# A change to a kernel

A Trainium2 kernel in raw Bass. Each change is traced through the code before it is run; then its result is given, and at the end why.

## The inputs

The reference program's inputs, by name, type and shape:

~~~text
L0_attn_hidden_states: float32 [8, 256, 256]
L0_attn_Wq: float32 [2048, 256]
L0_attn_Wk: float32 [8192, 256]
L0_attn_Wv: float32 [8192, 256]
L0_attn_conv_q: float32 [2048, 4]
L0_attn_conv_k: float32 [8192, 4]
L0_attn_conv_v: float32 [8192, 4]
L0_attn_Wf1: float32 [128, 256]
L0_attn_Wf2: float32 [2048, 128]
L0_attn_Wb: float32 [64, 256]
L0_attn_A_log: float32 [16]
L0_attn_dt_bias: float32 [2048]
L0_attn_Wg1: float32 [128, 256]
L0_attn_bg1: float32 [128]
L0_attn_Wg2: float32 [2048, 128]
L0_attn_bg2: float32 [2048]
L0_attn_onorm_w: float32 [128]
L0_attn_Wo: float32 [256, 2048]
L0_ffn_SU_ug: float32 [256]
L0_ffn_SU_dp: float32 [1024]
L0_ffn_Wscale_ug: float32 [2048]
L0_ffn_Wscale_dp: float32 [256]
L0_ffn_W_up: float32 [1024, 256]
L0_ffn_W_gate: float32 [1024, 256]
L0_ffn_W_down: float32 [256, 1024]
~~~

## The kernel

This version passes the check below. Parts that the changes do not touch are left out, as marked.

~~~python
from contextlib import ExitStack
import numpy as np
import concourse.bass as bass
from concourse import mybir
F32 = mybir.dt.float32
U32 = mybir.dt.uint32
ALU = mybir.AluOpType
ACT = mybir.ActivationFunctionType
P = 128
T = 256
D = 256
R = 4
# ... lines 13 to 18 stand in the diff
         (1, 30), (1, 31), (1, 32), (1, 33), (1, 34), (1, 35), (1, 36), (1, 37), (1, 1), (1, 2),
         (1, 4), (1, 5), (1, 7), (1, 8), (1, 10), (1, 11), (1, 13), (1, 14), (1, 16), (1, 17))
# ... lines 21 to 27 stand in the diff
    c = np.zeros((P, C_END), np.float32)
    r = np.arange(P)
    c[:, C_ID:C_ID + P] = np.eye(P)
    c[:, C_ONE:C_ONE + P] = 1.0
    had = np.array([[(-1.0) ** bin(i & j).count("1") for j in range(P)] for i in range(P)])
    c[:, C_HAD:C_HAD + P] = had
    c[:, C_RESET:C_RESET + 512] = (np.arange(512) % 32 != 0)[None]
    c[:, C_BD:C_BD + 32] = (r[:, None] // 32) == (np.arange(32)[None] // 8)
    ts, m = r % 8, (r % 32) // 8
    def mask(tokens, ok):
        out = np.zeros((P, 4, 5, len(tokens)), np.float32)
# ... lines 39 to 43 left out
    c[:, C_M0:C_M1] = mask((1, 3, 5, 7), lambda t, j: ts == t - 1)
    c[:, C_M1:C_M2] = mask((2, 3, 6, 7), lambda t, j: ts // 2 == t // 2 - 1)
    c[:, C_M2:C_SMALL] = mask((4, 5, 6, 7), lambda t, j: ts < 4)
    c[:, C_SMALL] = 1e-5
# ... lines 48 to 53 stand in the diff
    return c
class Stream:
    def __init__(self, e):
        self.e, self.stood = e, {}
    def wait_ge(self, sem, n):
        if n > self.stood.get(sem.name, 0):
            self.stood[sem.name] = n
            self.e.wait_ge(sem, n)
class Tiles:
    pass
def nth(s, per, j):
    return max(0, s * per + j + 1)
def every(s, per):
    return max(0, (s + 1) * per)
def build(nc, x, out, wkq, wv, wo, vec, wf1, wg1, wb, bg1, wu, wd, fvec, wsd, cst, B, H):
    NT = B * T // 512
    NS = NT * H
# ... lines 71 to 73 left out
    with ctx:
        def sem(name):
            return ctx.enter_context(nc.semaphore(name))
        def dram(name, shape):
            return nc.dram_tensor(name, shape, F32, kind="Internal").ap()
        x1_d = dram("x1_d", [TOK, D])
        x2_d = dram("x2_d", [TOK, D])
        xnT_d = dram("xnT_d", [NT, P, 2, 512])
        fg_d = dram("fg_d", [NT, P, 2, 512])
        beta_d = dram("beta_d", [TOK, H * R])
        wuh_d = dram("wuh_d", [P, 2, 2 * INTER])
        wdh_d = dram("wdh_d", [P, 8, D])
# ... lines 86 to 94 stand in the diff
        d_cst = sem("d_cst")
        s_phase = sem("s_phase")
        def by_tile(a):
            return a.rearrange("(n j p) d -> n p j d", j=4, p=P)
        def ffn_tiles(first):
# ... lines 100 to 102 left out
            def sb(name, shape):
                return tctx.enter_context(nc.sbuf_tensor(f"{name}{tag}", shape, F32))
# ... lines 105 to 114 left out
            f.xt = sb("xt", [P, 2, 4, D])
            f.xn = sb("xn", [P, 4, D])
            f.wuh = sb("wuh", [P, 2, 2 * INTER])
            f.wdh = sb("wdh", [P, 8, D])
            f.xT = sb("xT", [P, 2, 512])
            f.gs = sb("gs", [P, 2, 512])
            f.x1 = sb("x1", [P, 2, 4, D])
            f.hh = sb("hh", [P, 8, 512])
            if first:
                f.wut = sb("wut", [P, 2, 2 * INTER])
                f.wdt = sb("wdt", [P, 8, D])
                f.wsb = sb("wsb", [P, D])
# ... lines 127 to 135 left out
            f.d_wd, f.d_fv, f.d_low = (sem(f"d_{n}{tag}") for n in ("wd", "fv", "low"))
            f.d_wu, f.d_x, f.d_o, f.d_p = ([sem(f"d_{n}{tag}{i}") for i in range(2)] for n in ("wu", "x", "o", "p"))
            f.d_fold = sem(f"d_fold{tag}")
            f.s_s1, f.s_fly, f.s_mm, f.s_act, f.s_vec = (sem(f"s_{n}{tag}") for n in ("s1", "fly", "mm", "act", "vec"))
            f.s_ln, f.s_sd = ([sem(f"s_{n}{tag}{i}") for i in range(2)] for n in ("ln", "sd"))
# ... lines 141 to 170 left out
        def ffn_sync(e, f):
            w = Stream(e)
            r = Tiles()
            def load():
# ... lines 175 to 184 left out
                if NU:
                    w.wait_ge(a_k, every(NS - 1, 5))
# ... lines 187 to 193 left out
            def store(n):
# ... lines 195 to 197 left out
                e.dma_start(f.dst[n], f.x1[:, n % 2]).then_inc(f.d_o[n % 2], 16)
# ... lines 199 to 214 left out
        def ffn_sync_first(e, f, preload):
            w = Stream(e)
            r = ffn_sync(e, f)
            if f.first:
# ... lines 219 to 225 left out
                e.dma_start(cs[:, :], cst[:, 0:C_HAD]).then_inc(d_cst, 16)
# ... lines 227 to 244 left out
        def ffn_tensor(e, f):
            w = Stream(e)
            def mm(o, l, r, start, stop):
                return e.matmul(o, l, r, start=start, stop=stop, skip_group_check=True)
            def bank_for(*use):
                i = f.place[use]
                if f.prev[i] is not None:
                    w.wait_ge(*f.emptied[f.prev[i]])
                elif i < f.cut:
                    w.wait_ge(a_E, every(NS - 1, 8))
                    w.wait_ge(v_Pd, every(NS - 1, 16))
                return bank[f.at[i]]
# ... lines 257 to 267 left out
            def turn(what, n, count):
# ... lines 269 to 330 left out
        def ffn_scalar(e, f):
# ... lines 332 to 336 left out
            def deviation(n, count):
                w.wait_ge(d_cst, 16)
                w.wait_ge(f.s_ln[count], nth(n, 4, 1))
                e.activation(f.sd[:, 0:4], f.mv[:, :, 1], ACT.Sqrt, bias=eps_c).then_inc(f.s_sd[count], 1)
# ... lines 341 to 345 left out
            def fold_up(n):
                w.wait_ge(f.d_fv, 16)
                w.wait_ge(f.s_fly, 2 * n + 2)
                for a in range(2):
                    e.activation(f.wuh[:, a, 512 * n:512 * n + 512], full("wu", a, n)[:, :], ACT.Copy,
                                 scale=sug[:, a:a + 1]).then_inc(f.s_act, 1)
            def gate(n, k):
# ... lines 353 to 355 left out
                e.activation(f.gs[:, k % 2, :], full("gate", n, k)[:, :], ACT.Silu,
                             scale=f.s1[:, 8 + k:9 + k]).then_inc(f.s_act, 1)
            def low(n):
# ... lines 359 to 364 left out
                e.activation(f.fg[:, n % 2, 1, :], full("g", n, 0)[:, :], ACT.Identity,
                             bias=f.b1[:, 0:1]).then_inc(f.s_act, 1)
# ... lines 367 to 396 left out
        def ffn_vector(e, f):
# ... lines 398 to 402 left out
            def scales():
                w.wait_ge(f.d_fv, 16)
                e.scalar_tensor_tensor(out=f.s1[:, 0:8], in0=wsu, scalar=1.0 / 16, in1=sdp, op0=MUL, op1=MUL).then_inc(f.s_s1, 1)
                e.tensor_scalar(f.s1[:, 8:16], wsg, 1.0 / 16, None, MUL).then_inc(f.s_s1, 1)
            def fly_up(n):
                w.wait_ge(f.d_wu[n // 2], 32 if n < 2 else 16)
                c = slice(512 * n, 512 * n + 512)
                e.tensor_tensor(f.wut[:, 0, c], f.wuh[:, 0, c], f.wuh[:, 1, c], ADD).then_inc(f.s_fly, 1)
                e.tensor_tensor(f.wut[:, 1, c], f.wuh[:, 0, c], f.wuh[:, 1, c], SUB).then_inc(f.s_fly, 1)
            def fly_down(i, src, dst):
# ... lines 413 to 416 left out
                e.tensor_tensor(d4[:, :, 0], s4[:, :, 0], s4[:, :, 1], ADD).then_inc(f.s_fly, 1)
                e.tensor_tensor(d4[:, :, 1], s4[:, :, 0], s4[:, :, 1], SUB).then_inc(f.s_fly, 1)
            def fold_down():
                for a in range(8):
                    e.scalar_tensor_tensor(out=f.wdh[:, a, :], in0=full("wd", a, 0)[:, 0:D], scalar=1.0 / 64,
                                           in1=f.wsb[:, :], op0=MUL, op1=MUL).then_inc(f.s_vec, 1)
# ... lines 423 to 439 left out
            def up(n, k):
# ... lines 441 to 450 left out
                e.scalar_tensor_tensor(out=f.hh[:, k, :], in0=o[:, :], scalar=f.s1[:, k:k + 1],
                                       in1=f.gs[:, k % 2, :], op0=MUL, op1=MUL).then_inc(f.s_vec, 1)
            def down(n, j):
                if n >= 2:
                    w.wait_ge(f.d_o[n % 2], 16 * (n // 2))
                e.tensor_tensor(f.x1[:, n % 2, j, :], full("down", n, j)[:, 0:D], f.xt[:, n % 2, j, :],
                                ADD).then_inc(f.s_vec, 1)
# ... lines 458 to 506 left out
        def sb(name, shape):
            return tctx.enter_context(nc.sbuf_tensor(name, shape, F32))
# ... lines 509 to 513 left out
        rn = sb("rn", [P, 2, 512])
# ... lines 515 to 519 left out
        X = sb("X", [P, 4, 16, 5, 8])
        X0 = sb("X0", [P, 16, 60])
        KQ = sb("KQ", [P, 2, 64, 5, 8])
# ... lines 523 to 525 left out
        hon = sb("hon", [P, 1])
        sq = sb("sq", [P, 512])
        kdec = sb("kdec", [P, 4, P])
        Pd = sb("Pd", [P, 16, 5, 8])
        V = sb("V", [P, 2, 16, P])
        kexp = sb("kexp", [P, 2, 16, P])
        kdT = sb("kdT", [P, 2, 16, P])
        qn = sb("qn", [P, 2, 512])
        E = sb("E", [P, 2, 16, 3, 32])
# ... lines 535 to 540 left out
        kn = sb("kn", [P, R, 8])
# ... lines 542 to 544 left out
        sg = sb("sg", [P, 2, 512])
        egl = sb("egl", [P, 3, 16])
        Ztf = sb("Ztf", [P, 16, P])
        Zc = sb("Zc", [P, 16, 64])
        Ztc = sb("Ztc", [P, 16, 32])
        Ys = sb("Ys", [P, 8, 32])
        Rs = sb("Rs", [P, 2, P])
# ... lines 552 to 557 stand in the diff
        cw = vc[:, 0:H * 4 * NBLK]
        dtb = vc[:, H * 36:H * 37]
        bg2 = vc[:, H * 37:H * 38]
        alog = vc[:, H * 38:H * 39]
        onw = vc[:, H * 39:H * 39 + 1]
        x1 = sb("x1m", [P, 2, 4, D])
# ... lines 564 to 566 left out
        d_vc, d_fd, d_fe = (sem(f"d_{n}") for n in ("vc", "fd", "fe"))
        d_wk, d_wv, d_wo, d_xn = ([sem(f"d_{n}{i}") for i in range(2)] for n in ("wk", "wv", "wo", "xn"))
        d_lb, d_x1, d_x2 = ([sem(f"d_{n}{i}") for i in range(2)] for n in ("lb", "xr", "xs"))
        s_posa, s_zero = sem("s_posa"), sem("s_zero")
        p_k, p_v, p_gate, p_decay, p_norm = (sem(f"p_{n}") for n in ("k", "v", "gate", "decay", "norm"))
        p_turn, p_prod, p_vt = (sem(f"p_{n}") for n in ("turn", "prod", "vt"))
# ... lines 573 to 586 stand in the diff
            for p in range(-1, NS + 3):
                for what, j, back, s_emptied, per, place in order:
                    if 0 <= p - back < NS:
                        before[what, j, p - back] = k % count, latest[k % count]
                        latest[k % count] = s_emptied, nth(p - back, per, place)
                        k += 1
            return before
# ... lines 594 to 600 stand in the diff
            ("vturn", 3, 2, a_vt, 4, 3), ("turn", 1, 1, a_kdT, 4, 1), ("k", 0, -1, v_ck, 15, 2),
            ("k", 1, -1, v_ck, 15, 5), ("turn", 2, 1, a_kdT, 4, 2),
        ], 2)
        acc_use = turns([
            ("k", 2, 0, a_k, 5, 2), ("v", 0, 1, a_v, 4, 0), ("v", 1, 1, a_v, 4, 1),
            ("k", 3, 0, a_k, 5, 3), ("k", 4, 0, a_k, 5, 4), ("v", 2, 1, a_v, 4, 2),
            ("v", 3, 1, a_v, 4, 3), ("k", 0, -1, a_k, 5, 0), ("k", 1, -1, a_k, 5, 1),
# ... lines 608 to 610 left out
        def delta_sync(e, ffn):
# ... lines 612 to 620 left out
            def load_wo(s):
                w.wait_ge(p_out, every(s - 2, 2))
                e.dma_start(WO[:, s % 2, :], wo[s % H]).then_inc(d_wo[s % 2], 16)
# ... lines 624 to 640 left out
            def load_x1(n):
                w.wait_ge(d_x2[n % 2], 16 * (n // 2))
                e.dma_start(x1[:, n % 2], by_tile(x1_d)[n]).then_inc(d_x1[n % 2], 16)
# ... lines 644 to 664 left out
            for p in range(-1, NS + 3):
                s = p - 3
                if 0 <= s < NS:
# ... lines 668 to 670 left out
                    if h == H - 1:
                        w.wait_ge(v_out, every(s, 2))
                        e.dma_start(by_tile(x2_d)[n], x1[:, n % 2]).then_inc(d_x2[n % 2], 16)
# ... lines 674 to 701 left out
        def delta_tensor(e, ffn):
# ... lines 703 to 710 left out
            def mm(o, l, r, start=True, stop=True):
                return e.matmul(o, l, r, start=start, stop=stop, skip_group_check=True)
            def bank_for(what, j, s):
                i, emptied = bank_use[what, j, s]
                if emptied:
                    w.wait_ge(*emptied)
                return bank[i]
            def keys(xx):
                return xx[:, 0:R, :].rearrange("p i t -> p (i t)")
            def project_k(s, b):
# ... lines 721 to 725 left out
                o = bank_for("k", b, s)
                mm(o[:, :], WK[:, s % 2, b * P:(b + 1) * P], xnT[:, n % 2, 0, :], True, False)
                mm(o[:, :], WK[:, s % 2, (5 + b) * P:(6 + b) * P], xnT[:, n % 2, 1, :], False, True).then_inc(p_k, 1)
            def project_v(s, b):
# ... lines 730 to 734 left out
                o = bank_for("v", b, s)
                mm(o[:, :], WV[:, s % 2, b * P:(b + 1) * P], xnT[:, n % 2, 0, :], True, False)
                mm(o[:, :], WV[:, s % 2, (4 + b) * P:(5 + b) * P], xnT[:, n % 2, 1, :], False, True).then_inc(p_v, 1)
            def gate(s):
# ... lines 739 to 743 left out
                o = bank_for("gate", 0, s)
                mm(o[:, :], WV[:, s % 2, 8 * P:9 * P], fg[:, 1, :]).then_inc(p_gate, 1)
            def decay(s):
# ... lines 747 to 750 left out
                w.wait_ge(d_fd, 16 * (n + 1))
                o = bank_for("decay", 0, s)
                mm(o[:, :], WK[:, s % 2, 10 * P:11 * P], fg[:, 0, :]).then_inc(p_decay, 1)
            def total(s):
                if not 0 <= s < NS:
# ... lines 756 to 762 stand in the diff
                o = bank_for("vturn", q, s)
                w.wait_ge(a_v, every(s, 4))
                for c in range(4):
                    ins = e.transpose(o[:, P * c:P * c + P], V[:, s % 2, 4 * q + c, :], ident)
                ins.then_inc(p_vt, 1)
            def turn(s, q):
                if not 0 <= s < NS:
                    return
                o = bank_for("turn", q, s)
# ... lines 772 to 775 left out
            def products(s, q, l):
                if not 0 <= s < NS:
                    return
                if l == 0:
                    w.wait_ge(v_Pd, nth(s, 16, 4 * q - 1))
                    w.wait_ge(a_E, nth(s, 8, 2 * q - 1))
                    w.wait_ge(g_X0, nth(s, 4, q))
                else:
                    w.wait_ge(v_X, nth(s, 16, 4 * q + l - 1))
                for ii in range(4):
                    gb = 4 * ii
                    o3 = bank[3][:, 120 * ii:120 * ii + 120].rearrange("p (g c) -> p g c", g=3)
                    for g in range(4):
                        o = bank[2][half(g), 100 * ii:100 * ii + 100]
                        xg = X[:, max(l - 1, 0), gb + g]
                        if l == 0:
                            ins = mm(o[:, 0:60], X0[:, gb + g, 0:32], X0[:, gb + g, :])
                        elif l == 1:
                            ins = mm(o[:, 60:80], keys(xg),
                                     xg.rearrange("p i (a c b) -> p (i a) c b", a=2, c=2)[:, :, 1, :])
                        elif l == 2:
                            ins = mm(o[:, 80:100], keys(xg), xg[:, :, 4:8])
                    for p in range(2):
                        if l == 3:
                            ins = mm(o3[64 * p:64 * p + 32, 2 * p, :], keys(X[:, 2, gb + 2 * p]),
                                     X[:, 2, gb + 2 * p + 1].rearrange("p i t -> p (i t)"))
# ... lines 802 to 805 left out
            def first(s, hb):
# ... lines 807 to 810 left out
                w.wait_ge(a_E, every(s, 8))
# ... lines 812 to 831 left out
            def third(s, hb):
# ... lines 833 to 835 left out
                for c in range(8):
                    u = 8 * hb + c
                    ins = mm(bank[4][64:128, 64 * c:64 * c + 64], E[0:64, s % 2, u, 1:3].rearrange("p g c -> p (g c)"),
                             Zc[0:64, u, :])
                ins.then_inc(p_inv[2], 1)
            def fourth(s, hb):
# ... lines 842 to 844 left out
                for c in range(8):
                    u = 8 * hb + c
                    ins = mm(bank[4][0:64, 64 * c:64 * c + 64], Y4[64:128, c, :], Ztf[64:128, u, 64:128])
                ins.then_inc(p_inv[3], 1)
            def rhs(s, hb, c):
# ... lines 850 to 855 left out
                else:
                    w.wait_ge(v_S, nth(s, 12, 2 * (c - 2) + hb))
                mm(bank[5 + hb][:, 0:P], kexp[:, s % 2, u, :], S[:, hb, c % 2, :]).then_inc(p_rhs, 1)
            def solve(s, hb, c):
# ... lines 860 to 864 left out
                else:
                    w.wait_ge(v_Rs, nth(s, 14, 2 * (c - 1) + hb))
                mm(bank[5 + hb][:, P:2 * P], Ztf[:, 8 * hb + c, :], Rs[:, hb, :]).then_inc(p_sol, 1)
            def update(s, hb, c):
                if not 0 <= s < NS:
                    return
                u = 8 * hb + c
                if c == 0:
# ... lines 873 to 879 stand in the diff
                o = bank[7][:, 32 * u:32 * u + 32]
                ins = mm(o, Us[:, hb, :], At[:, s % 2, u, :], True, c == 0)
                if c:
                    ins = mm(o, S[:, hb, c % 2, :], qn[:, s % 2, 32 * u:32 * u + 32], False, True)
                ins.then_inc(p_o, 1)
            def mean_square(s):
                if not 0 <= s < NS:
# ... lines 887 to 898 stand in the diff
                    ins = mm(b[:, D * j:D * j + D], o2[:, t0:t0 + P], WO[:, s % 2, :])
                ins.then_inc(p_out, 1)
            w.wait_ge(d_cst, 16)
            for p in range(-1, NS + 3):
# ... lines 903 to 907 left out
                turn(p - 2, 3)
# ... lines 909 to 1023 left out
        def delta_scalar(e, ffn):
# ... lines 1025 to 1032 left out
            def act(o, i, f, bias=0.0, scale=1.0):
                if f == ACT.Copy:
                    return e.activation(o, i, f, scale=scale)
                return e.activation(o, i, f, bias=bias, scale=scale)
# ... lines 1037 to 1041 left out
            def tap_k(s, b):
                if not 0 <= s < NS:
                    return
                w.wait_ge(p_k, nth(s, 5, b))
                c0 = ((s % H) * NBLK + b) * 4
                act(acc_for("k", b, s), bank[bank_use["k", b, s][0]][:, :], ACT.Copy,
                    scale=cw[:, c0 + 3:c0 + 4]).then_inc(a_tapk, 1)
            def tap_v(s, b):
# ... lines 1050 to 1053 left out
                act(acc_for("v", b, s), bank[bank_use["v", b, s][0]][:, :], ACT.Copy,
                    scale=cw[:, c0 + 3:c0 + 4]).then_inc(a_tapv, 1)
            def silu_k(s, b):
# ... lines 1057 to 1061 left out
                w.wait_ge(v_qn, every(s - 2, 1))
                w.wait_ge(v_ck, nth(s, 15, 3 * b + 2))
                av = acc[:, acc_use["k", b, s][0], :].rearrange("p (g t) -> p g t", t=8)
                act(KQ[:, s % 2, :, b, :], av, ACT.Silu).then_inc(a_k, 1)
            def silu_v(s, b):
                if not 0 <= s < NS:
                    return
                w.wait_ge(v_Rs, every(s - 2, 14))
                w.wait_ge(v_cv, nth(s, 12, 3 * b + 2))
                av = acc[:, acc_use["v", b, s][0], :].rearrange("p (g t) -> p g t", t=8)
                dst = V[:, s % 2].rearrange("p u (g i t) -> p (u g) i t", g=4, i=R)[:, :, b, :]
                act(dst, av, ACT.Silu).then_inc(a_v, 1)
            def gate_out(s):
                if not 0 <= s < NS:
# ... lines 1076 to 1082 stand in the diff
                if not 0 <= s < NS:
                    return
                h, r = s % H, rn[:, 0, :]
                if k == 0:
                    w.wait_ge(p_decay, every(s, 1))
                    w.wait_ge(a_F, every(s - 1, 12))
                    act(r, bank[bank_use["decay", 0, s][0]][:, :], ACT.Abs, bias=dtb[:, h:h + 1]).then_inc(a_decay, 1)
                if k == 1:
                    w.wait_ge(a_decay, nth(s, 3, 0))
                    act(r, r, ACT.Exp, scale=-1.0).then_inc(a_decay, 1)
                if k == 2:
                    w.wait_ge(a_decay, nth(s, 3, 1))
                    act(r, r, ACT.Ln, bias=one_c).then_inc(a_decay, 1)
            def above(s):
# ... lines 1097 to 1101 left out
                act(sp_t[:, :], bank[bank_use["decay", 0, s][0]][:, :], ACT.Relu, bias=dtb[:, h:h + 1]).then_inc(a_relu, 1)
            def square(s):
                if not 0 <= s < NS:
# ... lines 1105 to 1121 stand in the diff
                if k == 0:
                    w.wait_ge(v_n2, every(s, 1))
                    w.wait_ge(v_knT, every(s - 1, 1))
                    act(kn[:, :, :].rearrange("p i t -> p t i"), Cn[:, :, :], ACT.Ln, scale=float(2 ** LN_SHIFT)).then_inc(a_kn, 1)
                else:
                    w.wait_ge(a_kn, nth(s, 2, 0))
                    act(kn[:, :, :], kn[:, :, :], ACT.Exp, scale=0.5, bias=unshift_c).then_inc(a_kn, 1)
            def turned_v(s, q):
# ... lines 1130 to 1132 left out
                act(V[:, s % 2, 4 * q:4 * q + 4, :].rearrange("p n d -> p (n d)"),
                    bank[bank_use["vturn", q, s][0]][:, :], ACT.Copy).then_inc(a_vt, 1)
            def factors(s, l):
# ... lines 1136 to 1139 left out
                if l == 0:
                    w.wait_ge(v_C, every(s, 1))
                    w.wait_ge(g_kexp, every(s - 1, 4))
                    w.wait_ge(v_qn, every(s - 1, 1))
                    w.wait_ge(g_X0, every(s - 1, 4))
                    w.wait_ge(v_X, every(s - 1, 16))
                    act(Fe[:, 0, :], C[:, :], ACT.Exp, scale=nA).then_inc(a_F, 1)
                    w.wait_ge(v_S, every(s - 3, 12))
                    act(egl[:, s % 3, :], C[:, 31:512:32], ACT.Exp, scale=nA).then_inc(a_F, 1)
                    act(F0[:, :], sp_t[:, 1:512:2], ACT.Exp, scale=nA).then_inc(a_F, 1)
                    return
                d = rn[:, l % 2, :]
                w.wait_ge(v_d, nth(s, 5, l - 1))
                if l < 5:
                    dvw = d.rearrange("p (n a b) -> p n a b", a=2, b=1 << l)
                    fvw = Fl[:, l - 1, :].rearrange("p (n a b) -> p n a b", a=2, b=1 << l)
                    act(fvw[:, :, 0, :], dvw[:, :, 0, :], ACT.Exp, scale=pA).then_inc(a_F, 1)
                    act(fvw[:, :, 1, :], dvw[:, :, 1, :], ACT.Exp, scale=nA).then_inc(a_F, 1)
                else:
                    act(Fe[:, 1, :], d, ACT.Exp, scale=nA).then_inc(a_F, 1)
            def turned(s, q):
# ... lines 1161 to 1163 left out
                if q == 0:
                    w.wait_ge(p_o, every(s - 2, 16))
                act(kdT[:, s % 2, 4 * q:4 * q + 4, :].rearrange("p n d -> p (n d)"),
                    bank[bank_use["turn", q, s][0]][:, :], ACT.Copy).then_inc(a_kdT, 1)
            def keep(s, b):
                if not 0 <= s < NS:
                    return
                w.wait_ge(p_prod, nth(s, 20, 5 * b + 4))
                w.wait_ge(p_o, every(s - 2, 16))
                w.wait_ge(v_bd, every(s - 2, 1))
                n = slice(4 * b, 4 * b + 4)
                src = bank[3][:, 0:480].rearrange("p (n g c) -> p n g c", n=4, g=3)
                act(E[:, s % 2, n].rearrange("p n g c -> p (n g) c"), src[:, :, :, 0:32].rearrange("p n g c -> p (n g) c"),
                    ACT.Copy).then_inc(a_E, 1)
                act(At[:, s % 2, n, 8:32].rearrange("p n (g t) -> p n g t", g=3), src[:, :, :, 32:40], ACT.Copy).then_inc(a_E, 1)
            def place(s, g):
# ... lines 1180 to 1183 left out
                w.wait_ge(p_o, every(s - 1, 16))
                act(Ztf[q, :, q], Ztc[q, :, :], ACT.Copy).then_inc(a_Ztf, 1)
            def shift(s):
# ... lines 1187 to 1190 left out
                act(Zc[32:64, :, 32:64], Zc[32:64, :, 0:32], ACT.Copy).then_inc(a_Zc, 1)
            def first(s, hb):
# ... lines 1193 to 1195 left out
                act(Ys[:, :, :].rearrange("p n c -> p (n c)"), bank[4][:, 0:256], ACT.Copy).then_inc(a_Ys, 1)
            def second(s, hb):
# ... lines 1198 to 1203 left out
                act(Zc[32:64, n, 0:32], pv[32:64], ACT.Copy, scale=-1.0).then_inc(a_W, 1)
                act(Ztf[0:32, n, 32:64], pv[0:32], ACT.Copy, scale=-1.0).then_inc(a_W, 1)
                act(Ztf[64:96, n, 96:128], pv[64:96], ACT.Copy, scale=-1.0).then_inc(a_W, 1)
            def third(s, hb):
# ... lines 1208 to 1210 left out
                act(Y4[64:128, :, :].rearrange("p n c -> p (n c)"), bank[4][64:128, :], ACT.Copy).then_inc(a_Y4, 1)
            def fourth(s, hb):
# ... lines 1213 to 1215 left out
                act(Ztf[0:64, 8 * hb:8 * hb + 8, 64:128], bank[4][0:64, :].rearrange("p (n c) -> p n c", n=8),
                    ACT.Copy, scale=-1.0).then_inc(a_Z, 1)
            def rhs(s, hb, c):
# ... lines 1219 to 1221 left out
                w.wait_ge(a_vt, every(s, 4))
                w.wait_ge(v_knT, every(s, 1))
                w.wait_ge(p_sol, nth(s - 1, 16, 14 + hb))
                act(Rs[:, hb, :], V[:, s % 2, u, :], ACT.Copy, scale=knT[:, s % 2, u:u + 1]).then_inc(a_Rs, 1)
            def update(s, hb, c):
# ... lines 1227 to 1229 left out
                act(S[:, hb, 1, :], bank[5 + hb][:, 2 * P:3 * P], ACT.Copy, scale=-1.0).then_inc(a_S, 1)
            def solve(s, hb, c):
                if not 0 <= s < NS:
                    return
                w.wait_ge(p_sol, nth(s, 16, 2 * c + hb))
                act(Us[:, hb, :], bank[5 + hb][:, P:2 * P], ACT.Copy).then_inc(a_Us, 1)
            def out_square(s):
# ... lines 1237 to 1253 stand in the diff
            act(hbg[:, :], bg2, ACT.Copy, scale=0.5).then_inc(s_posa, 1)
            w.wait_ge(s_posa, 2)
            w.wait_ge(s_zero, 8)
            for p in range(-1, NS + 3):
# ... lines 1258 to 1264 left out
                tap_k(p, 2)
# ... lines 1266 to 1295 left out
                tap_k(p, 3)
                out_square(p - 3)
                e.preload_act_table_set("natural_log_exp_and_others")
# ... lines 1299 to 1311 stand in the diff
                place(p - 2, 0)
                place(p - 2, 1)
                place(p - 2, 2)
# ... lines 1315 to 1329 left out
                keep(p - 1, 2)
                spare(p - 2, 33)
                turned_v(p - 2, 3)
                silu_v(p - 1, 2)
                first(p - 2, 1)
# ... lines 1335 to 1345 stand in the diff
                tap_k(p + 1, 0)
                third(p - 2, 1)
                factors(p, 0)
# ... lines 1349 to 1351 left out
                keep(p - 1, 3)
# ... lines 1353 to 1359 left out
                tap_k(p + 1, 1)
# ... lines 1361 to 1366 left out
        def delta_vector(e, ffn):
# ... lines 1368 to 1375 left out
            def tt(o, a, b, op):
                return e.tensor_tensor(o, a, b, op)
            def stt(o, a, sc, b, op0, op1):
                return e.scalar_tensor_tensor(out=o, in0=a, scalar=sc, in1=b, op0=op0, op1=op1)
            def tap(s, b, j, i, m):
# ... lines 1381 to 1384 left out
                return stt(av[:, :, k:T], bv[:, :, 0:T - k], cw[:, c0 + m:c0 + m + 1], av[:, :, k:T], MUL, ADD)
            def conv_k(s, b, m):
# ... lines 1387 to 1390 left out
                else:
                    w.wait_ge(v_ck, nth(s, 15, 3 * b + 1 - m))
                tap(s, b, acc_use["k", b, s][0], bank_use["k", b, s][0], m).then_inc(v_ck, 1)
            def conv_v(s, b, m):
# ... lines 1395 to 1400 left out
                tap(s, 5 + b, acc_use["v", b, s][0], bank_use["v", b, s][0], m).then_inc(v_cv, 1)
            def softplus(s):
# ... lines 1403 to 1406 left out
                tt(sp_t[:, :], sp_t[:, :], rn[:, 0, :], ADD).then_inc(v_sp, 1)
            def add_up(s):
                if not 0 <= s < NS:
                    return
                w.wait_ge(v_sp, every(s, 1))
                w.wait_ge(a_F, every(s - 1, 12))
                e.tensor_tensor_scan(C[:, :], cs[:, C_RESET:C_RESET + 512], sp_t[:, :], 0.0, MUL, ADD).then_inc(v_C, 1)
            def clamp(s):
# ... lines 1415 to 1428 stand in the diff
                d = rn[:, l % 2, :]
# ... lines 1430 to 1436 stand in the diff
                if l < 5:
                    b = 1 << l
                    cv = C[:, :].rearrange("p (n b) -> p n b", b=2 * b)
                    tt(d.rearrange("p (n b) -> p n b", b=2 * b), cv,
                       cv[:, :, b - 1:b].broadcast_to([P, 256 // b, 2 * b]), SUB).then_inc(v_d, 1)
                else:
                    cv = C[:, :].rearrange("p (n t) -> p n t", t=32)
                    tt(d.rearrange("p (n t) -> p n t", t=32), cv[:, :, 31:32].broadcast_to([P, 16, 32]), cv,
                       SUB).then_inc(v_d, 1)
# ... lines 1446 to 1452 stand in the diff
                    Fe[:, 0, :].rearrange("p (g t) -> p g t", t=8), MUL, MUL).then_inc(v_qn, 1)
# ... lines 1454 to 1460 stand in the diff
                tt(X[:, l - 1], KQ[:, s % 2, 16 * q:16 * q + 16], f.unsqueeze(2).broadcast_to([P, 16, 5, 8]),
                   MUL).then_inc(v_X, 1)
            def evacuate(s, b, l):
# ... lines 1464 to 1467 left out
                pd = Pd[:, n]
                rows = pd.rearrange("p n i t -> p (n i) t")
                def put(o, m, cols, d, c):
                    mk = cs[:, m:m + cols].bitcast(U32).rearrange("p (n c) -> p n c", c=c)
                    return e.copy_predicated(o, mk, d.rearrange("p n (a c) -> p n a c", c=c))
                if l == 0:
                    w.wait_ge(p_prod, nth(s, 20, 5 * b + 4))
                    w.wait_ge(v_in, every(s - 1, 1))
                    w.wait_ge(v_bd, every(s - 1, 1))
                    e.copy_predicated(pd.rearrange("p n i t -> p n (i t)"),
                                      cs[:, C_MD:C_M0].bitcast(U32).rearrange("p (n c) -> p n c", n=4),
                                      src[:, :, 0:40]).then_inc(v_Pd, 1)
                else:
                    w.wait_ge(v_Pd, nth(s, 16, 4 * b + l - 1))
                if l == 1:
                    put(rows[:, :, 1:8:2], C_M0, 80, src[:, :, 40:60], 4).then_inc(v_Pd, 1)
                if l == 2:
                    put(pd.rearrange("p n i (a c b) -> p (n i a) c b", a=2, c=2)[:, :, 1, :], C_M1, 80,
                        src[:, :, 60:80], 2).then_inc(v_Pd, 1)
                if l == 3:
                    put(rows[:, :, 4:8], C_M2, 80, src[:, :, 80:100], 4).then_inc(v_Pd, 1)
            def diagonal(s):
                if not 0 <= s < NS:
                    return
                w.wait_ge(v_Pd, every(s, 16))
                w.wait_ge(a_E, every(s, 8))
                bd = cs[:, C_BD:C_BD + 32].bitcast(U32).rearrange("p (g t) -> p g t", g=4)
                e.copy_predicated(At[:, s % 2, :, :].rearrange("p n (g t) -> p n g t", g=4),
                                  bd.unsqueeze(1).broadcast_to([P, 16, 4, 8]),
                                  Pd[:, :, 4, :].unsqueeze(2).broadcast_to([P, 16, 4, 8])).then_inc(v_bd, 1)
            def take(s):
                if not 0 <= s < NS:
                    return
                w.wait_ge(v_Pd, every(s, 16))
# ... lines 1502 to 1505 left out
            def norm(s, k):
# ... lines 1507 to 1510 left out
                if k == 0:
# ... lines 1512 to 1514 left out
                    e.tensor_scalar(Cn[:, :, :], LD, 1e-24, None, MAX).then_inc(v_n2, 1)
                elif k == 1:
                    w.wait_ge(v_n2, every(s, 1))
                    w.wait_ge(a_kn, nth(s, 2, 0))
                    e.reciprocal(Cn[:, :, :], Cn[:, :, :]).then_inc(v_Cn, 1)
                else:
                    w.wait_ge(v_Cn, nth(s, 2, 0))
                    w.wait_ge(d_lb[n % 2], 128 * (n // 2 + 1))
                    tt(Cn[:, :, :], Cn[:, :, :], beta, MUL).then_inc(v_Cn, 1)
            def weigh(s):
# ... lines 1525 to 1528 left out
                tt(la, la, Cn[:, :, :].unsqueeze(3).broadcast_to([P, 8, R, 32]), MUL).then_inc(v_LA, 1)
            def lengths(s):
                if not 0 <= s < NS:
                    return
                w.wait_ge(a_kn, every(s, 2))
                w.wait_ge(v_Rs, every(s - 2, 14))
                e.transpose(knT[:, s % 2, :], kn[:, :, :].rearrange("p i t -> p (i t)")).then_inc(v_knT, 1)
# ... lines 1536 to 1545 left out
            def turn(s):
# ... lines 1547 to 1551 left out
            def rhs(s, hb, c):
# ... lines 1553 to 1557 left out
                stt(Rs[:, hb, :], V[:, s % 2, u, :], knT[:, s % 2, u:u + 1], bank[5 + hb][:, 0:P], MUL, ADD).then_inc(v_Rs, 1)
            def update(s, hb, c):
# ... lines 1560 to 1563 left out
                if c == 1:
                    w.wait_ge(a_F, nth(s, 12, 1))
                    w.wait_ge(a_S, nth(s, 2, hb))
                else:
                    w.wait_ge(v_S, nth(s, 12, 2 * (c - 2) + hb))
# ... lines 1569 to 1593 stand in the diff
            e.tensor_scalar(negA[:, :], posA[:, :], -1.0, None, MUL).then_inc(s_zero, 1)
            e.memset(Pd[:, :, :, :], 0.0).then_inc(s_zero, 1)
            e.tensor_scalar(hon[:, :], onw, 0.5 * SCALE, None, MUL).then_inc(s_zero, 1)
# ... lines 1597 to 1602 left out
            for p in range(-1, NS + 3):
# ... lines 1604 to 1657 left out
                conv_k(p, 3, 0)
                evacuate(p - 1, 0, 2)
                evacuate(p - 1, 0, 3)
# ... lines 1661 to 1672 stand in the diff
                output(p - 3, 1)
                evacuate(p - 1, 1, 3)
                unfold(p - 2, 0)
                unfold(p - 2, 1)
                turn(p - 2)
# ... lines 1678 to 1699 left out
                distance(p, 1)
                evacuate(p - 1, 3, 0)
                evacuate(p - 1, 3, 1)
# ... lines 1703 to 1709 stand in the diff
                norm(p - 1, 1)
                conv_k(p + 1, 0, 1)
                norm(p - 1, 2)
# ... lines 1713 to 1736 left out
        def delta_gpsimd(e):
            w = Stream(e)
            def spread(s, q, what):
                if not 0 <= s < NS:
                    return
                kq = KQ[:, s % 2]
                def scaled(o, f, hf):
                    f = f[:, P * q + 64 * hf:P * q + 64 * hf + 64].rearrange("p (g t) -> p g t", t=8)
                    g0 = 16 * q + 8 * hf
                    return e.tensor_tensor(o.rearrange("p u (g i t) -> p (u g) i t", g=4, i=R), kq[:, g0:g0 + 8, 0:R, :],
                                           f.unsqueeze(2).broadcast_to([P, 8, R, 8]), MUL)
                w.wait_ge(a_k, nth(s, 5, 3))
                w.wait_ge(a_F, every(s, 12))
# ... lines 1750 to 1754 left out
                else:
                    w.wait_ge(p_o, every(s - 2, 16))
# ... lines 1757 to 1759 left out
                    ins.then_inc(g_kexp, 1)
            def level(s, q):
                if not 0 <= s < NS:
# ... lines 1763 to 1769 stand in the diff
                e.tensor_tensor(X0[:, :, 40:60].rearrange("p g (i t) -> p g i t", t=4), kk[:, :, :, 1:8:2],
                                f.unsqueeze(2).broadcast_to([P, 16, 5, 4]), MUL).then_inc(g_X0, 1)
            def begin(s):
# ... lines 1773 to 1779 left out
                for k in range(2):
                    for hf in range(2):
                        a = 32 * hf + 17 * k
                        e.tensor_scalar(flat[:, a:a + 463:66], Cn[:, :, 2 * hf + k], half_c[hf], None,
                                        MUL).then_inc(g_init, 1)
            def rows(s, j0):
# ... lines 1786 to 1789 left out
                for j in range(j0, min(j0 + 4, 31)):
# ... lines 1791 to 1793 left out
                    e.tensor_tensor(tmp, LA[:, j + 1:32, 8 * (j % R) + j // R].unsqueeze(2).broadcast_to([P, rr, cc]),
                                    LZ[:, j, 0:cc].unsqueeze(1).broadcast_to([P, rr, cc]), MUL).then_inc(g_row, 1)
# ... lines 1796 to 1867 left out
def kernel(**a):
# ... lines 1869 to 1873 left out
    H = g["L0_attn_A_log"].shape[0]
    def halves(w):
        return w.T.reshape(2, P, -1).transpose(1, 0, 2)
    L = "L0_attn_"
# ... lines 1878 to 1886 left out
    wo = g[L + "Wo"].reshape(D, H, P).transpose(1, 2, 0)
# ... lines 1888 to 1912 left out
~~~

## The check

Each version is built for the chip and then run in the instruction-level simulator with its race detector on. The run must end, and the outputs must be finite and agree with the reference within bounds. A version can fail by a data race, a semaphore race, a deadlock, NaN or inf, wrong values, a read of memory that it has not written, or a refusal by the build. The simulator fills memory that was never written with NaN and refuses most reads of bytes that still belong to an earlier tile. The race detector takes semaphore waits and drains, with what follows from them, as order. Queue order serves between TensorE's matmuls and transposes, except in the row-tile case below; on another engine it does not order a compute instruction's write after an earlier compute instruction's read, whatever the distance. It also counts as data races, when nothing orders them, two engines on one PSUM bank and 32-partition quadrant, reads included; two matmuls from different row tiles of one tiling mode into one bank and quadrant; and two Pool instructions in which different Q7 cores both read or both write the same 16 partitions, the cores being counted from each operand's start partition. A wait on an engine's compute instruction covers its earlier compute instructions. Most reads of SBUF or PSUM bytes last written under another tensor's name are refused, padding included.

## Change 1, to the kernel above

~~~diff
--- before.py
+++ after.py
@@ -13,6 +13,7 @@
 INTER = 1024
 SCALE = 128.0 ** -0.5
 LN_SHIFT = 20
+RMS_SHIFT = 30
 NBLK = 9
 UNITS = 13
 DRAIN = ((2, 10), (2, 11), (2, 13), (2, 14), (2, 16), (2, 17), (2, 19), (2, 20), (2, 22), (2, 23),
@@ -21,7 +22,7 @@
 MUL, ADD, SUB, MAX = ALU.mult, ALU.add, ALU.subtract, ALU.max
 C_ID, C_ONE, C_RESET, C_BD, C_MD = 0, 128, 256, 768, 800
 C_M0, C_M1, C_M2, C_SMALL = 960, 1040, 1120, 1200
-C_SEL = C_SMALL + 4
+C_SEL = C_SMALL + 5
 C_HAD = C_SEL + 18
 C_END = C_HAD + P
 def constants():
@@ -48,6 +49,7 @@
     c[:, C_SMALL + 1] = 0.5 * LN_SHIFT * np.log(2.0)
     c[:, C_SMALL + 2] = 1.0
     c[:, C_SMALL + 3] = -0.5 * LN_SHIFT * np.log(2.0)
+    c[:, C_SMALL + 4] = 0.5 * RMS_SHIFT * np.log(2.0)
     c[:, C_SEL:C_SEL + 16] = (r[:, None] % 16) == np.arange(16)[None]
     for half in range(2):
         c[:, C_SEL + 16 + half] = r % 32 // 16 == half
@@ -86,9 +88,8 @@
         bank = [ctx.enter_context(nc.psum_tensor(f"bank{i}", [P, 512], F32)) for i in range(8)]
         cs = ctx.enter_context(nc.sbuf_tensor("cs", [P, C_HAD], F32))
         ident = cs[:, C_ID:C_ID + P]
-        ones = cs[:, C_ONE:C_ONE + P]
         eps_c = cs[:, C_SMALL:C_SMALL + 1]
-        shift_c = cs[:, C_SMALL + 1:C_SMALL + 2]
+        shift_c = cs[:, C_SMALL + 4:C_SMALL + 5]
         unshift_c = cs[:, C_SMALL + 3:C_SMALL + 4]
         one_c = cs[:, C_SMALL + 2:C_SMALL + 3]
         half_c = [cs[:, C_SEL + 16 + half:C_SEL + 17 + half] for half in range(2)]
@@ -552,6 +553,8 @@
         Us = sb("Us", [P, 2, P])
         S = sb("S", [P, 2, 2, P])
         o2 = sb("o2", [P, 512])
+        qlen = sb("qlen", [P, 4, 4])
+        rstd = sb("rstd", [P, 2, 4])
         WO = sb("WO", [P, 2, D])
         LB = sb("LB", [P, 2, 8, H * R])
         vc = sb("vc", [P, H * 4 * NBLK + 3 * H + 1])
@@ -573,14 +576,14 @@
         p_inv = [sem(f"p_inv{i}") for i in range(4)]
         p_rhs, p_sol, p_upd, p_o, p_ms, p_out = (sem(f"p_{n}") for n in ("rhs", "sol", "upd", "o", "ms", "out"))
         a_tapk, a_tapv, a_k, a_v, a_gate, a_decay = (sem(f"a_{n}") for n in ("tapk", "tapv", "k", "v", "gate", "decay"))
-        a_sq, a_rn, a_F, a_kdT, a_E, a_vt, a_kn = (sem(f"a_{n}") for n in ("sq", "rn", "F", "kdT", "E", "vt", "kn"))
+        a_sq, a_wo, a_F, a_kdT, a_E, a_vt, a_kn = (sem(f"a_{n}") for n in ("sq", "wo", "F", "kdT", "E", "vt", "kn"))
         a_Ztf, a_Zc, a_Ys, a_W, a_Y4, a_Z = (sem(f"a_{n}") for n in ("Ztf", "Zc", "Ys", "W", "Y4", "Z"))
         a_Rs, a_Us, a_S, a_osq, a_ms, a_relu = (sem(f"a_{n}") for n in ("Rs", "Us", "S", "osq", "ms", "relu"))
         v_ck, v_cv, v_sp, v_C = (sem(f"v_{n}") for n in ("ck", "cv", "sp", "C"))
-        v_max, v_kq, v_d, v_qn, v_X, v_Pd, v_bd = (sem(f"v_{n}") for n in ("max", "kq", "d", "qn", "X", "Pd", "bd"))
+        v_max, v_d, v_qn, v_X, v_Pd, v_bd = (sem(f"v_{n}") for n in ("max", "d", "qn", "X", "Pd", "bd"))
         v_in, v_LA, v_Zc, v_Ztc = (sem(f"v_{n}") for n in ("in", "LA", "Zc", "Ztc"))
         v_n2, v_Cn, v_knT = (sem(f"v_{n}") for n in ("n2", "Cn", "knT"))
-        v_Rs, v_S, v_o, v_out = (sem(f"v_{n}") for n in ("Rs", "S", "o", "out"))
+        v_Rs, v_S, v_o, v_ms, v_out = (sem(f"v_{n}") for n in ("Rs", "S", "o", "ms", "out"))
         g_zero, g_kdec, g_kexp, g_copy, g_X0, g_init, g_row = (sem(f"g_{n}") for n in ("zero", "kdec", "kexp", "copy", "X0", "init", "row"))
         def turns(order, count):
             before, latest, k = {}, [None] * count, 0
@@ -594,7 +597,7 @@
         bank_use = turns([
             ("turn", 3, 2, a_kdT, 4, 3), ("k", 2, 0, v_ck, 15, 8), ("v", 0, 1, v_cv, 12, 2),
             ("decay", 0, 0, a_relu, 1, 0), ("v", 1, 1, v_cv, 12, 5), ("k", 3, 0, v_ck, 15, 11),
-            ("ms", 0, 3, a_ms, 3, 0), ("k", 4, 0, v_ck, 15, 14), ("out", 0, 3, v_out, 2, 0),
+            ("ms", 0, 3, v_ms, 1, 0), ("k", 4, 0, v_ck, 15, 14), ("out", 0, 3, v_out, 2, 0),
             ("out", 1, 3, v_out, 2, 1), ("gate", 0, 1, a_gate, 1, 0), ("vturn", 0, 2, a_vt, 4, 0),
             ("v", 2, 1, v_cv, 12, 8), ("v", 3, 1, v_cv, 12, 11), ("vturn", 1, 2, a_vt, 4, 1),
             ("vturn", 2, 2, a_vt, 4, 2), ("turn", 0, 1, a_kdT, 4, 0), ("norm", 0, 0, v_max, 1, 0),
@@ -756,7 +759,9 @@
                     return
                 o = bank_for("norm", 0, s)
                 w.wait_ge(a_sq, every(s, 1))
-                mm(o[:, :], ones, sq[:, :]).then_inc(p_norm, 1)
+                for j in range(4):
+                    ins = mm(o[:, j:j + 1], sq[:, P * j:P * j + P], one_c)
+                ins.then_inc(p_norm, 1)
             def turn_v(s, q):
                 if not 0 <= s < NS:
                     return
@@ -873,7 +878,8 @@
                     w.wait_ge(v_bd, every(s, 1))
                     w.wait_ge(a_kdT, every(s, 4))
                     w.wait_ge(v_qn, every(s, 1))
-                    w.wait_ge(v_o, every(s - 1, 2))
+                    w.wait_ge(v_o, every(s - 1, 1))
+                    w.wait_ge(a_osq, every(s - 1, 1))
                 w.wait_ge(a_Us, nth(s, 16, 2 * c + hb))
                 if c < 7:
                     mm(bank[5 + hb][:, 2 * P:3 * P], kdT[:, s % 2, u, :], Us[:, hb, :]).then_inc(p_upd, 1)
@@ -887,12 +893,14 @@
                     return
                 o = bank_for("ms", 0, s)
                 w.wait_ge(a_osq, every(s, 1))
-                mm(o[:, :], ones, o2[:, :]).then_inc(p_ms, 1)
+                for j in range(4):
+                    ins = mm(o[:, j:j + 1], sq[:, P * j:P * j + P], one_c)
+                ins.then_inc(p_ms, 1)
             def output(s, q):
                 if not 0 <= s < NS:
                     return
-                w.wait_ge(v_o, every(s, 2))
-                w.wait_ge(d_wo[s % 2], 16 * (s // 2 + 1))
+                w.wait_ge(v_o, every(s, 1))
+                w.wait_ge(a_wo, every(s, 1))
                 b = bank_for("out", q, s)
                 for j in range(2):
                     t0 = P * (2 * q + j)
@@ -1076,7 +1084,7 @@
                     return
                 h = s % H
                 w.wait_ge(p_gate, every(s, 1))
-                w.wait_ge(v_o, every(s - 2, 2))
+                w.wait_ge(v_o, every(s - 2, 1))
                 act(sg[:, s % 2, :], bank[bank_use["gate", 0, s][0]][:, :], ACT.Tanh, scale=0.5,
                     bias=hbg[:, h:h + 1]).then_inc(a_gate, 1)
             def decay(s, k):
@@ -1105,17 +1113,13 @@
                     return
                 w.wait_ge(a_k, every(s, 5))
                 w.wait_ge(p_norm, every(s - 1, 1))
+                w.wait_ge(p_ms, every(s - 3, 1))
                 act(sq[:, :].rearrange("p (g t) -> p g t", t=8), KQ[:, s % 2, :, 4, :], ACT.Square).then_inc(a_sq, 1)
-            def root(s, k):
-                if not 0 <= s < NS:
-                    return
-                r = rn[:, 0, :]
-                if k == 0:
-                    w.wait_ge(v_max, every(s, 1))
-                    act(r, r, ACT.Ln, scale=float(2 ** LN_SHIFT)).then_inc(a_rn, 1)
-                else:
-                    w.wait_ge(a_rn, nth(s, 2, 0))
-                    act(r, r, ACT.Exp, scale=-0.5, bias=shift_c).then_inc(a_rn, 1)
+            def fold(s):
+                if not 0 <= s < NS:
+                    return
+                w.wait_ge(d_wo[s % 2], 16 * (s // 2 + 1))
+                act(WO[:, s % 2, :], WO[:, s % 2, :], ACT.Copy, scale=hon[:, 0:1]).then_inc(a_wo, 1)
             def length(s, k):
                 if not 0 <= s < NS:
                     return
@@ -1237,17 +1241,19 @@
                 if not 0 <= s < NS:
                     return
                 w.wait_ge(p_o, every(s, 16))
-                w.wait_ge(p_out, every(s - 1, 2))
-                act(o2[:, :], bank[7][:, :], ACT.Square, scale=SCALE).then_inc(a_osq, 1)
+                w.wait_ge(p_ms, every(s - 1, 1))
+                w.wait_ge(p_norm, every(min(s + 2, NS - 1), 1))
+                act(sq[:, :], bank[7][:, :], ACT.Square).then_inc(a_osq, 1)
             def out_root(s, k):
                 if not 0 <= s < NS:
                     return
+                r = rstd[:, s % 2, :]
                 if k == 0:
-                    w.wait_ge(p_ms, every(s, 1))
-                    act(o2[:, :], bank[bank_use["ms", 0, s][0]][:, :], ACT.Ln, bias=eps_c, scale=1.0 / P).then_inc(a_ms, 1)
+                    w.wait_ge(v_ms, every(s, 1))
+                    act(r, r, ACT.Ln, scale=float(2 ** RMS_SHIFT)).then_inc(a_ms, 1)
                 else:
-                    w.wait_ge(a_ms, nth(s, 3, 0))
-                    act(o2[:, :], o2[:, :], ACT.Exp, scale=-0.5).then_inc(a_ms, 2)
+                    w.wait_ge(a_ms, nth(s, 2, 0))
+                    act(r, r, ACT.Exp, scale=-0.5, bias=shift_c).then_inc(a_ms, 1)
             w.wait_ge(d_cst, 16)
             w.wait_ge(d_vc, 16)
             act(posA[:, :], alog, ACT.Exp).then_inc(s_posa, 1)
@@ -1299,13 +1305,14 @@
                 decay(p, 2)
                 spare(p - 3, 22)
                 spare(p - 3, 23)
+                keep(p - 1, 0)
+                tap_k(p, 4)
                 out_root(p - 3, 0)
                 out_root(p - 3, 1)
-                keep(p - 1, 0)
-                tap_k(p, 4)
                 keep(p - 1, 1)
                 silu_k(p, 3)
                 silu_v(p - 1, 1)
+                fold(p - 3)
                 gate_out(p - 1)
                 turned_v(p - 2, 0)
                 shift(p - 2)
@@ -1335,11 +1342,9 @@
                 rhs(p - 2, 0, 0)
                 silu_v(p - 1, 3)
                 e.preload_act_table_set("natural_log_exp_and_others")
-                root(p, 0)
                 spare(p - 2, 34)
                 turned(p - 1, 1)
                 second(p - 2, 1)
-                root(p, 1)
                 spare(p - 2, 35)
                 solve(p - 2, 0, 0)
                 rhs(p - 2, 1, 0)
@@ -1415,14 +1420,8 @@
                 if not 0 <= s < NS:
                     return
                 w.wait_ge(p_norm, every(s, 1))
-                w.wait_ge(v_sp, every(s, 1))
-                e.tensor_scalar(rn[:, 0, :], bank[bank_use["norm", 0, s][0]][:, :], 1e-24, None, MAX).then_inc(v_max, 1)
-            def scale(s):
-                if not 0 <= s < NS:
-                    return
-                c = KQ[:, s % 2, :, 4, :]
-                w.wait_ge(a_rn, every(s, 2))
-                tt(c, c, rn[:, 0, :].rearrange("p (g t) -> p g t", t=8), MUL).then_inc(v_kq, 1)
+                w.wait_ge(v_ms, every(s - 4, 1))
+                e.tensor_scalar(qlen[:, s % 4, :], bank[bank_use["norm", 0, s][0]][:, 0:4], 1e-24, 1e-5, MAX, MUL).then_inc(v_max, 1)
             def distance(s, l):
                 if not 0 <= s < NS:
                     return
@@ -1430,7 +1429,7 @@
                 if l == 1:
                     w.wait_ge(a_F, every(s - 1, 12))
                 elif l == 2:
-                    w.wait_ge(v_kq, every(s, 1))
+                    w.wait_ge(v_sp, every(s, 1))
                 else:
                     w.wait_ge(a_F, nth(s, 12, 3 + 2 * (l - 3) + 1))
                 w.wait_ge(v_C, every(s, 1))
@@ -1446,7 +1445,7 @@
             def query(s):
                 if not 0 <= s < NS:
                     return
-                w.wait_ge(v_kq, every(s, 1))
+                w.wait_ge(a_k, every(s, 5))
                 w.wait_ge(a_F, nth(s, 12, 0))
                 w.wait_ge(p_o, every(s - 2, 16))
                 stt(qn[:, s % 2, :].rearrange("p (g t) -> p g t", t=8), KQ[:, s % 2, :, 4, :], -1.0,
@@ -1454,7 +1453,7 @@
             def levels(s, q, l):
                 if not 0 <= s < NS:
                     return
-                w.wait_ge(v_kq, every(s, 1))
+                w.wait_ge(a_k, every(s, 5))
                 w.wait_ge(a_F, nth(s, 12, 2 + 2 * l))
                 w.wait_ge(p_prod, nth(s, 20, 5 * (q - 1) + l))
                 f = Fl[:, l - 1, 128 * q:128 * q + 128].rearrange("p (g t) -> p g t", t=8)
@@ -1569,25 +1568,33 @@
                 w.wait_ge(p_o, nth(s, 16, 2 * (c - 1) + hb))
                 stt(S[:, hb, (c + 1) % 2, :], S[:, hb, c % 2, :], egl[:, s % 3, u:u + 1], bank[5 + hb][:, 2 * P:3 * P],
                     MUL, SUB).then_inc(v_S, 1)
-            def gated(s, k):
-                if not 0 <= s < NS:
-                    return
-                if k == 0:
-                    w.wait_ge(a_ms, every(s, 3))
-                    w.wait_ge(a_gate, every(s, 1))
-                    stt(o2[:, :], sg[:, s % 2, :], 1.0, o2[:, :], ADD, MUL).then_inc(v_o, 1)
-                else:
-                    w.wait_ge(v_o, nth(s, 2, 0))
-                    stt(o2[:, :], bank[7][:, :], hon[:, 0:1], o2[:, :], MUL, MUL).then_inc(v_o, 1)
+            def gated(s):
+                if not 0 <= s < NS:
+                    return
+                w.wait_ge(a_osq, every(s, 1))
+                w.wait_ge(a_gate, every(s, 1))
+                w.wait_ge(p_out, every(s - 1, 2))
+                stt(o2[:, :], sg[:, s % 2, :], 1.0, bank[7][:, :], ADD, MUL).then_inc(v_o, 1)
+            def deviation(s):
+                if not 0 <= s < NS:
+                    return
+                w.wait_ge(p_ms, every(s, 1))
+                w.wait_ge(v_max, every(s, 1))
+                w.wait_ge(v_out, every(s - 2, 2))
+                stt(rstd[:, s % 2, :], bank[bank_use["ms", 0, s][0]][:, 0:4], SCALE * SCALE / P, qlen[:, s % 4, :], MUL, ADD).then_inc(v_ms, 1)
             def output(s, q):
                 if not 0 <= s < NS:
                     return
                 h, n = s % H, s // H
                 w.wait_ge(d_x1[n % 2], 16 * (n // 2 + 1))
+                w.wait_ge(a_ms, every(s, 2))
                 w.wait_ge(p_out, nth(s, 2, q))
                 w.wait_ge(v_out, nth(s - 1, 2, q))
-                xv = x1[:, n % 2, 2 * q:2 * q + 2, :].rearrange("p j d -> p (j d)")
-                tt(xv, bank[bank_use["out", q, s][0]][:, :], xv, ADD).then_inc(v_out, 1)
+                for j in range(2 * q, 2 * q + 2):
+                    xv = x1[:, n % 2, j, :]
+                    ins = stt(xv, bank[bank_use["out", q, s][0]][:, D * (j % 2):D * (j % 2) + D], rstd[:, s % 2, j:j + 1], xv,
+                              MUL, ADD)
+                ins.then_inc(v_out, 1)
             w.wait_ge(d_cst, 16)
             w.wait_ge(d_vc, 16)
             w.wait_ge(s_posa, 2)
@@ -1661,12 +1668,12 @@
                 query(p - 1)
                 spare(p - 3, 22)
                 spare(p - 3, 23)
-                gated(p - 3, 0)
-                gated(p - 3, 1)
+                gated(p - 3)
                 conv_k(p, 4, 2)
                 conv_k(p, 4, 1)
                 conv_k(p, 4, 0)
                 evacuate(p - 1, 1, 0)
+                deviation(p - 3)
                 output(p - 3, 0)
                 evacuate(p - 1, 1, 1)
                 evacuate(p - 1, 1, 2)
@@ -1703,7 +1710,6 @@
                 evacuate(p - 1, 3, 2)
                 evacuate(p - 1, 3, 3)
                 take(p - 1)
-                scale(p)
                 norm(p - 1, 0)
                 distance(p, 2)
                 conv_k(p + 1, 0, 2)
@@ -1763,7 +1769,7 @@
                     return
                 kk = KQ[:, s % 2, 16 * q:16 * q + 16]
                 f = F0[:, 64 * q:64 * q + 64].rearrange("p (g t) -> p g t", t=4)
-                w.wait_ge(v_kq, every(s, 1))
+                w.wait_ge(a_k, every(s, 5))
                 w.wait_ge(a_F, nth(s, 12, 2))
                 w.wait_ge(p_prod, nth(s, 20, 5 * (q - 1)))
                 e.tensor_copy(X0[:, :, 0:40], kk.rearrange("p g i t -> p g (i t)")).then_inc(g_copy, 1)
~~~

### Trace

1. Hunks in order.
- `RMS_SHIFT = 30`; `C_SEL` moves up one column; column `C_SMALL + 4` holds 15·ln2; `shift_c` points there; `ones` goes.
- New SBUF tensors `qlen` [P,4,4] and `rstd` [P,2,4].
- Semaphores: `a_rn` becomes `a_wo`, `v_kq` goes, `v_ms` is new; the "ms" bank is emptied by `v_ms`.
- TensorE `total` and `mean_square`: four one-column matmuls, `sq` stationary, `one_c` moving. `update` waits on `v_o` (per 1) and `a_osq`. `output` waits on `a_wo`.
- ScalarE: `gate_out` count; `square` waits on `p_ms`; `root` goes; `fold` scales `WO` in place; `out_square` writes `sq`; `out_root` works on `rstd`; the order moves.
- VectorE: `clamp` writes `qlen`; `scale` goes; `distance`, `query`, `levels` get new waits; `gated` is one op; `deviation` is new; `output` is two `stt` per q.
- GpSimd `level` waits on `a_k`.

2. Constants. `C_SMALL` = 1200, `C_SEL` = 1205, `C_HAD` = 1223. `cs` is [P, C_HAD] and the load is `cst[:, 0:C_HAD]`, so column 1204 is written. `one_c` is column 1202, value 1.0. Offsets stay consistent.

3. Arithmetic. Before: o = o_raw/|q|, result 0.5·SCALE·onw·(1+sg)·o / sqrt(SCALE²·mean(o²) + 1e-5). After: `rstd` = SCALE²/P·Σo_raw² + 1e-5·max(|q|², 1e-24). Then exp(−0.5·ln(x·2³⁰) + 15·ln2) = x^−0.5, which absorbs the 1/|q|. `mm(o[:, j:j + 1], sq[:, P * j:P * j + P], one_c)` gives 128 tokens on partitions, column j, the same layout as `x1[:, n % 2, j, :]`. `hon` is per partition of `WO`, the contraction index. Each one-column matmul has start set, which clears bits only, so columns 0 to 3 keep their data. The smallest Ln input is 1e-29·2³⁰ ≈ 1e-20, finite.

4. Is `sq`, now shared, ordered? ScalarE trip p runs `out_square(p - 3)`; the call to `square` is left out. For s = 0: `out_square(0)` waits `p_norm` ≥ every(2,1) = 3, the read of `square(2)`. `square(3)` waits `p_ms` ≥ every(0,1) = 1, the read by `mean_square(0)`. At the end, `min(s + 2, NS - 1)` caps the count at NS, which is reachable. Both writes follow the previous read.

5. Bank 7. `gated` waits `a_osq` every(s,1), so the VectorE read follows the ScalarE read, and that one waited on `p_o`. `update` at c == 0 waits on both `v_o` and `a_osq` of s−1. `o2` is rewritten after `p_out` every(s−1,2). No two engines meet there.

6. Is there a cycle around `deviation`? ScalarE order: `keep(p-1,0)`, `tap_k(p,4)`, `out_root(p-3,0)`. VectorE order: `gated`, `conv_k(p,4,·)`, `evacuate(p-1,1,0)`, `deviation`, `output(p-3,0)`. `conv_k(p,4)` depends on `tap_k(p,4)`, which now precedes `out_root`. `evacuate(p-1,1,0)` needs `p_prod` nth(s,20,9), whose `products` wait is `a_E` nth(s,8,1), from `keep(p-1,0)`, also earlier. "ms" is entry 6 of the ring, bank 0; `("out", 0)` is entry 8, bank 0, and waits `v_ms`, which `deviation` raises before `output`. That part resolves.

7. Is there a cycle around `fold`? TensorE `output(p-3,0)` waits `a_wo`. ScalarE reaches `fold(p - 3)` after `keep(p - 1, 1)`, `silu_k(p, 3)`, `silu_v(p - 1, 1)`. `keep(s,1)` waits `p_prod` nth(s,20,5·1+4), the same count `evacuate(p-1,1,0)` waits for ahead of VectorE's `output`; those products need `v_Pd` nth(s,16,3), from `evacuate(p-1,0,3)`, earlier on VectorE. `silu_k(p,3)` needs `conv_k(p,3,0)`, also earlier. The TensorE call order (lines 909 to 1023) is left out. The printed lines show no cycle.

8. `WO`. `load_wo(s)` waits `p_out` every(s−2,2); that matmul waited `a_wo`, so the DMA follows `fold(s-2)`. `fold` waits `d_wo[s % 2]`: 16 for s = 0 and 1, 32 for s = 2. `hon` is written under `s_zero`, and ScalarE waits `s_zero` ≥ 8. Ordered.

9. `qlen` and `rstd`. `clamp(4)` writes slot 0 after `v_ms` ≥ 1, from `deviation(0)` in trip 3. `deviation(s)` waits `v_max` every(s,1). `deviation(2)` rewrites `rstd` slot 0 after `v_out` ≥ every(0,2) = 2; that increment sits on the last `stt` and covers the earlier one, and those waited `a_ms`. `a_ms` now counts 2 per step: nth(s,2,0) = 2s+1, every = 2s+2. In `output`, each `stt` has one PSUM input and an SBUF pointer scalar, which is legal.

10. Waits that left with removed blocks: `clamp` lost `v_sp`; `root` took `v_max` and `a_rn`; `scale` took `a_rn` and the `v_kq` increment. `rn[:, 0]` is now written by `decay(s)` on ScalarE, read by `softplus(s)`, written by `distance(s,2)` and `distance(s,4)`. `distance(s,2)` waits `v_sp`, which covers the read and the `decay` writes before it. l = 4 waits `a_F` nth(s,12,6), the second Exp of l = 2. `decay(s+1,0)` waits `a_F` every(s,12). The chain holds.

11. Readers of `KQ[:, s % 2]` against the overwrite `silu_k(s+2, b)`. The read-after-write side is `a_k` every(s,5) in `query`, `levels`, `level`. For the overwrite, `w.wait_ge(v_qn, every(s - 2, 1))` is printed and lines 1057 to 1061 are left out. The readers `query`, `levels`, `level`, `spread` are unchanged but for their waits, and `scale` read and wrote earlier than them.

12. One reader remains: `square(s)` reads `KQ[:, s % 2, :, 4, :]` on ScalarE, and `silu_k(s+2, 4)` writes it on the same engine, where queue order does not count. Before, the chain ran `a_sq` → `total` → `clamp` → `root` → `scale` → `v_kq` → `query` → `v_qn`. `query` now waits on `a_k` in place of `v_kq`, beside its waits on `a_F` and `p_o`. Does another chain remain? `total(s)` waits `a_sq`; `clamp(s)` waits `p_norm`. `silu_k(s+2,4)` waits `v_ck` nth(s+2,15,14), a VectorE instruction of trip s+2. By the ring order, "norm" of step s falls in trip s, so `clamp(s)` is earlier on VectorE, and a wait on the later instruction covers it. Also `out_square(s-2)`, in trip s+1 on ScalarE, waits `p_norm` every(s,1), ahead of trip s+2. The overwrite is ordered twice over.

13. GpSimd `level(s,q)` overwriting `X0` keeps `p_prod` nth(s,20,5(q−1)) and `a_F` nth(s,12,2). The "norm" bank is still emptied by `v_max`, the "ms" bank by nth(s,1,0) = s+1 of `v_ms`, its only reader being `deviation`. SBUF growth is 64 + 32 + 4 bytes per partition; the semaphore count is unchanged.

14. Weighing. No printed line gives a fault. What remains open is a cycle through `fold` and the unseen TensorE order, and Ln accuracy at the scaled inputs, on which the Trainium skill does not say. The riskiest new access is `out_square` writing the shared `sq`, closed by `w.wait_ge(p_norm, every(min(s + 2, NS - 1), 1))` and, on the other side, `w.wait_ge(p_ms, every(s - 3, 1))`. The version is expected to pass.

Verdict before the run: it passes the check (chance of passing: 66 in 100).

### Result

The version passed the check.

## Why change 1 passed

A near version failed with a data race:

~~~text
PsumBankConflict: PSUM bank conflict (core 0): DVE READ(bank7) and the earlier Activation READ(bank7) both use PSUM bank 7, partitions 0-31, and nothing orders them: the earlier instruction is Activation instruction #272 and engine DVE is only synchronized with Activation instructions through #271.
Prior Instruction I-42315 : ACT Activation wait:S[p_norm]>=3 out=[dt.float32@sq_set:[[512, 128], [1, 512]]] in=[dt.float32@bank7_set:[[512, 128], [1, 512]], 0, 1, 0] func=ActivationFunctionType.Square  update:S[a_osq]++1
[cut]
~~~

From that version to this one (the hunks that bear on the fault; 6 others are left out):

~~~diff
--- before.py
+++ after.py
@@ -1573,5 +1572,5 @@
                 if not 0 <= s < NS:
                     return
-                w.wait_ge(p_o, every(s, 16))
+                w.wait_ge(a_osq, every(s, 1))
                 w.wait_ge(a_gate, every(s, 1))
                 w.wait_ge(p_out, every(s - 1, 2))
~~~

The change could most easily have broken at bank 7. Before it, the VectorE read of `bank[7][:, :]` in `gated` stood behind `a_ms`, and through `p_ms` behind `a_osq`. The new `gated` drops the `a_ms` wait, so ScalarE's `act(sq[:, :], bank[7][:, :], ACT.Square)` and VectorE's `stt(o2[:, :], sg[:, s % 2, :], 1.0, bank[7][:, :], ADD, MUL)` both have the bank's data once `p_o` reaches every(s,16). `w.wait_ge(a_osq, every(s, 1))` orders them, and it also carries the `p_o` wait that `out_square` made.

The near version had `w.wait_ge(p_o, every(s, 16))` there, which orders the read after the matmuls only. Its message names an Activation read and a DVE read of bank 7, partitions 0-31. The earlier one, I-42315, writes `sq`, waits `p_norm>=3` and increments `a_osq`: `out_square(0)`, as every(2,1) = 3. The DVE was synchronized through #271, one short of #272. The DVE instruction is cut from the message; it is likely `gated(0)`.

The rule, from the message and from the Trainium skill, "PSUM — Partial Sum Buffer": two engines may not use one bank and quadrant unordered, reads included. That page reports status 1004 and wrong read data on trn2. Neither version was run on a chip here.

The trace in hindsight. Step 5 decided it: it put the VectorE read of bank 7 after the ScalarE read through `a_osq`, the wait whose absence failed the near version. Step 6 is false in one detail: it puts "ms" and `("out", 0)` in bank 0, but the ring has 23 entries and `k % count` runs on across trips, so the two share bank 0 in trip 3 and bank 1 in trip 4, and they part once `("k", 4)` drops out in the last trips; its conclusion of no cycle stands. Steps 4, 7 and 11 rested on left-out lines (the place of the `square` call, the TensorE call order, the first waits of `silu_k`), and step 12 took the trip of `clamp(s)` from the ring order. The pass settles, for the simulator only, the open cycle through `fold` and the Ln accuracy at the scaled inputs; step 14 ranked `sq` as riskiest, which no failing run tests.

To carry over. When a change shortens the wait chain before a VectorE read of a PSUM bank that ScalarE also reads, check that the new wait covers the other reader, and not only the matmul that filled the bank.
